# A change to a kernel

A Trainium2 kernel in raw Bass. Each change is traced through the code before it is run; then its result is given, and at the end why.

## The inputs

The reference program's inputs, by name, type and shape:

~~~text
x: float32 [128, 64, 128]
ctx_1024: float32 [128, 64, 128]
mask_1x1xSxS2_if1: int32 [1, 1, 64, 64]
mask_BxS2_if1: int32 [128, 64]
g_xattn: float32 [4]
g_ffn: float32 [4]
L0_xattn_Wq: float32 [128, 128]
L0_xattn_Wk: float32 [128, 128]
L0_xattn_Wv: float32 [128, 128]
L0_xattn_Wp: float32 [128, 128]
L0_xattn_bp: float32 [128]
L0_ffn_ln_gamma: float32 [128]
L0_ffn_ln_beta: float32 [128]
L0_ffn_router_w: float32 [8, 128]
L0_ffn_gate_up_w: float32 [8, 768, 128]
L0_ffn_down_w: float32 [8, 128, 384]
L0_ffn_shared_gate_up_w: float32 [256, 128]
L0_ffn_shared_down_w: float32 [128, 128]
L1_xattn_Wq: float32 [128, 128]
L1_xattn_bq: float32 [128]
L1_xattn_Wk: float32 [128, 128]
L1_xattn_bk: float32 [128]
L1_xattn_Wv: float32 [128, 128]
L1_xattn_bv: float32 [128]
L1_xattn_Wo: float32 [128, 128]
L1_xattn_bo: float32 [128]
L1_ffn_gate_w: float32 [8, 128]
L1_ffn_gate_b: float32 [8]
L1_ffn_rms_w: float32 [8]
L1_ffn_w1: float32 [8, 128, 256]
L1_ffn_b1: float32 [8, 256]
L1_ffn_w2: float32 [8, 256, 128]
L1_ffn_b2: float32 [8, 128]
L2_xattn_w_q: float32 [128, 128]
L2_xattn_w_k: float32 [128, 128]
L2_xattn_w_v: float32 [128, 128]
L2_xattn_w_o: float32 [128, 128]
L2_ffn_weight: float32 [128, 128]
L2_ffn_bias: float32 [128]
L3_xattn_Wq: float32 [16, 128, 8]
L3_xattn_bq: float32 [16, 8]
L3_xattn_Wk: float32 [16, 128, 8]
L3_xattn_bk: float32 [16, 8]
L3_xattn_Wv: float32 [16, 128, 8]
L3_xattn_bv: float32 [16, 8]
L3_xattn_Wo: float32 [128, 128]
L3_xattn_bo: float32 [128]
L3_ffn_router_w: float32 [8, 128]
L3_ffn_w1: float32 [8, 512, 128]
L3_ffn_b1: float32 [8, 512]
L3_ffn_w2: float32 [8, 128, 512]
L3_ffn_b2: float32 [8, 128]
~~~

## The kernel

This version passes the check below. Parts that the changes do not touch are left out, as marked.

~~~python
from contextlib import ExitStack
import numpy as np
import concourse.bass as bass
from concourse import mybir
F32 = mybir.dt.float32
F16 = mybir.dt.float16
BF16 = mybir.dt.bfloat16
F8 = mybir.dt.float8e4
I32 = mybir.dt.int32
ALU = mybir.AluOpType
ACT = mybir.ActivationFunctionType
AX = mybir.AxisListType.X
P = 128
BATCH, SEQ, D = 128, 64, 128
H, DH = 16, 8
TOK = BATCH * SEQ
TILES = TOK // P
LT = 4
CW = LT * P
CHUNKS = TILES // LT
NP = CHUNKS + 1
PAIRS = H // 2
SLOTS = DH + 1
HW = PAIRS * SLOTS
E = 8
EPS = 1e-5
NEG = 1e9
ATTN_SCALE = 1.0 / float(np.sqrt(np.float32(DH)))
GROUPS = {0: [3] * E + [1], 1: [2 * E], 3: [4] * E}
ROUTED = {0: E, 3: E}
K0 = 4
N_CONST = 16
N_INIT = 17
RSTEPS = {0: 22, 1: 13, 3: 21}
REXP = {0: (2, 18), 1: (7,), 3: (2,)}
QUSES = [5, 3, 3, 3]
def program(nc, a, out):
    with ExitStack() as ctx:
        def sb(name, shape, dt=F32):
            return ctx.enter_context(nc.sbuf_tensor(name, shape, dt))
        def psum(name, width):
            return ctx.enter_context(nc.psum_tensor(name, [P, width], F32))
        sems = {}
        def sem(name):
            sems[name] = ctx.enter_context(nc.semaphore(name))
            return sems[name]
# ... lines 47 to 79 left out
        rows = sb("rows", [1, 4, D])
        ones = sb("ones", [E, P])
# ... lines 82 to 107 left out
        psY = psum("psY", 512)
# ... lines 109 to 112 left out
        const_in, x_in, ctx_in, kexp_in, v2_in = map(sem, ("const_in", "x_in", "ctx_in", "kexp_in", "v2_in"))
# ... lines 114 to 119 left out
        s_ps, s_masked, s_neg, s_max, s_sub, p_ok, t_ps, phi_ok, plo_ok, pv_ps, rd_ok, att_ok = map(
            sem, ("s_ps", "s_masked", "s_neg", "s_max", "s_sub", "p_ok", "t_ps", "phi_ok", "plo_ok",
                  "pv_ps", "rd_ok", "att_ok"))
        at_ps, at_sb, y_ps, x_up = map(sem, ("at_ps", "at_sb", "y_ps", "x_up"))
        m_ok, m_keep = map(sem, ("m_ok", "m_keep"))
        FF = {}
# ... lines 126 to 130 left out
        CREDITED = [plo_ok, s_sub, s_masked, t_ps, pv_ps, att_ok, at_ps, at_sb, y_ps, x_up, s_ps,
# ... lines 132 to 134 left out
        def val(i, u, per, plus):
            return per * u + plus if i is None else i * (2 * per) + (per * u + plus)
        def barrier(e, n):
            e.drain().then_inc(phase_done, 1)
            e.wait_ge(phase_done, 5 * (n + 1))
        def xs(i, u, t, n=1):
            if i is None:
                return x_sb[:, (u * LT + t) * D:(u * LT + t + n) * D]
            return x_sb[:, bass.ds(i * (2 * CW) + (u * LT + t) * D, n * D)]
        def qbase(lay):
            return NP * sum(QUSES[:lay])
        def keep_of(lay, tile, u, s):
            m = tile[:, 0, 0:1, :] if lay == 1 else tile[:, u % 2, s:s + 1, :]
            return m.broadcast_to([P, H, SEQ])
        def v3(ap, n):
            return ap.rearrange("p (a b) -> p a b", a=n)
        block = ctx.enter_context(nc.Block())
        @block.sync
        def _(sp):
            nconst = [0]
            def load(dst, src, s=const_in, **kw):
                sp.dma_start(dst, src, **kw).then_inc(s, 16)
                nconst[0] += s is const_in
# ... lines 158 to 173 left out
            def attention(lay):
                load(w_att[:, 0:6 if lay == 0 else 4, :], a[f"watt{lay}"], watt_in)
                if lay != 2:
                    load(w_ffn[:, 0:a[f"wffn{lay}"].shape[1]], a[f"wffn{lay}"], wffn_in, max_dma_last_dim=8192)
                def ctx_load(i, u):
                    if i is None:
                        src = a["ctxT"][:, u * CW:(u + 1) * CW]
                    else:
                        src = a["ctxT"][:, bass.ds(sp.snap(i * (2 * CW) + u * CW), CW)]
                        sp.wait_ge(vlo_ok, val(i, u - 1, 1, lay * NP + 1))
                    sp.dma_start(ctxT[:, u % 2, :], src).then_inc(ctx_in, 16)
                def spread(i, u):
                    b = u % 2
                    if lay == 0:
                        sp.wait_ge(kt_ok, val(i, u, 1, 1))
                    else:
                        sp.wait_ge(q_ev, val(i, u, QUSES[lay], qbase(lay) + 1))
                    for h in range(H):
                        sp.dma_start(kexp[DH * h:DH * h + DH, b, h, :], kT[DH * h:DH * h + DH, :]).then_inc(kexp_in, 16)
                    sp.wait_ge(vlo_ok, val(i, u, 1, lay * NP + 1))
                    for part in range(2):
                        for half in range(2):
                            for e in range(2):
                                sp.dma_start(
                                    v2[64 * e:64 * e + 64, b, :, part, 2 * half + e, 0:64],
                                    v16[64 * half:64 * half + 64, part, :].rearrange(
                                        "p (t f) -> p t f", t=LT)[:, :, 64 * e:64 * e + 64]).then_inc(v2_in, 16)
                def masks(i, u):
                    at = slice(0, LT) if i is None else bass.ds(sp.snap(i * (2 * LT) + u * LT), LT)
                    sp.wait_ge(m_ok, val(i, u, 1, 1))
                    for b in range(2):
                        src = a["mask_bk"][:, b, at, :]
                        sp.dma_start(m_int[b * SEQ:(b + 1) * SEQ, :, :], src.broadcast_to([SEQ, LT, SEQ])).then_inc(mask_in, 16)
                def prepare(i, u):
                    if lay == 2:
                        masks(i, u)
                    spread(i, u)
                ctx_load(None, 0)
                sp.wait_ge(ctx_in, 16 * (lay * (NP + 1) + 1))
                ctx_load(None, 1)
                prepare(None, 0)
                with sp.Fori(0, CHUNKS // 2) as i:
                    for u in range(2):
                        prepare(i, u + 1)
                        ctx_load(i, u + 2)
                sp.wait_ge(kexp_in, 16 * H * NP * (lay + 1))
                sp.wait_ge(v2_in, 128 * NP * (lay + 1))
                sp.wait_ge(ctx_in, 16 * (NP + 1) * (lay + 1))
            for lay in range(4):
                attention(lay)
# ... lines 224 to 229 left out
        def _(pool):
# ... lines 231 to 234 left out
            def fill(ap, v):
                e.memset(ap, v).then_inc(init, 1)
                n_init[0] += 1
# ... lines 238 to 251 left out
            def ln(ph, i, u):
                n = val(i, u, 1, ph * NP + 1)
                e.wait_ge(ln_mv, n)
                e.tensor_tensor(ve[:, :], mv[:, :, 1], eps[:, :], ALU.add).then_inc(ln_eps, 1)
                e.wait_ge(ln_eps, n)
                e.tensor_tensor(rstd[:, :], ve[:, :], mhalf[:, :], ALU.pow).then_inc(ln_rstd, 1)
                if ph == 1:
                    n = val(i, u, 1, 1)
                    e.wait_ge(ln2_mv, n)
                    e.tensor_tensor(ve[:, :], mv[:, :, 1], eps[:, :], ALU.add).then_inc(ln2_eps, 1)
                    e.wait_ge(ln2_eps, n)
                    e.tensor_tensor(rstd[:, :], ve[:, :], mhalf[:, :], ALU.pow).then_inc(ln2_rstd, 1)
            def rope(i, u, k, dst, cos, sin, done, j):
                e.wait_ge(q_ev, val(i, u, 5, j + 2))
                e.tensor_tensor(dst, dst, cos, ALU.mult).then_inc(rope1, 1)
                rot = kv_rot[:, :].rearrange("p (a b) -> p a b", b=cos.shape[-1])
                e.tensor_tensor(rot, rot, sin, ALU.mult).then_inc(rope1, 1)
                e.wait_ge(rope1, val(i, u, 4, 2 * k + 2))
                e.tensor_tensor(dst, dst, rot, ALU.add).then_inc(done, 1)
            def rope_k(i, u):
                rope(i, u, 0, v3(kT[:, :], 8), cosk[:, :].rearrange("p (a b) -> p a b", a=1).broadcast_to([P, 8, SEQ]),
                     sink[:, :].rearrange("p (a b) -> p a b", a=1).broadcast_to([P, 8, SEQ]), kt_ok, 0)
            def rope_v(i, u):
                rope(i, u, 1, v3(v32[:, :], LT), cosv[:, :].rearrange("p (a b) -> p a b", a=1).broadcast_to([P, LT, D]),
                     sinv[:, :].rearrange("p (a b) -> p a b", a=1).broadcast_to([P, LT, D]), v32_ok, 2)
            def v_low(lay, i, u):
                e.wait_ge(vhi_ok, val(i, u, 1, lay * NP + 1))
                e.tensor_tensor(v16[:, 1, :], v32[:, :], v16[:, 0, :], ALU.subtract).then_inc(vlo_ok, 1)
            def mask_add(lay, i, u, s):
                k = keep_of(lay, negm, u, s)
                e.wait_ge(s_masked, val(i, u, LT, s + 1 + K0 + (lay - 1) * TILES))
                e.tensor_tensor(sc[:, s % 2], sc[:, s % 2], k, ALU.add).then_inc(s_neg, 1)
            def attention(lay):
                ln(2 * lay, None, 0)
                if lay == 0:
                    rope_k(None, 0)
                    rope_v(None, 0)
                v_low(lay, None, 0)
                with e.Fori(0, CHUNKS // 2) as i:
                    for u in range(2):
                        masked = lay in (1, 2)
                        ln(2 * lay, i, u + 1)
                        if masked:
                            mask_add(lay, i, u, 0)
                            mask_add(lay, i, u, 1)
                            mask_add(lay, i, u, 2)
                        if lay == 0:
                            rope_k(i, u + 1)
                            rope_v(i, u + 1)
                        v_low(lay, i, u + 1)
                        if masked:
                            mask_add(lay, i, u, 3)
            def route1(i, u):
                f = FF[1]
                e.wait_ge(f["r_seq"], val(i, u, RSTEPS[1], 3))
                e.tensor_tensor(rs[:, 1, :], rs[:, 0, :], eps1[:, :], ALU.add).then_inc(f["r_act"], 1)
                e.wait_ge(f["r_act"], val(i, u, 2, 1))
                e.tensor_tensor(rs[:, 2, :], rs[:, 1, :], mhalf[:, :], ALU.pow).then_inc(f["r_act"], 1)
            def feed_forward(lay):
                ln(2 * lay + 1, None, 0)
                if lay == 1:
                    route1(None, 0)
                with e.Fori(0, CHUNKS // 2) as i:
                    for u in range(2):
                        ln(2 * lay + 1, i, u + 1)
                        if lay == 1:
                            route1(i, u + 1)
# ... lines 319 to 324 left out
        def _(act):
# ... lines 326 to 329 left out
            def xt(ph, i, u):
                n = val(i, u, 1, ph * NP + 1)
                e.wait_ge(xt_ps, n)
                lay = ph // 2
                if i is not None or u >= 2:
                    if ph % 2 == 0:
                        e.wait_ge(q_ps, val(i, u - 1, QUSES[lay], qbase(lay)))
                    else:
                        e.wait_ge(FF[lay]["up_ps"], val(i, u - 1, sum(GROUPS[lay]), K0))
                if ph == 1:
                    e.activation(xT[:, u % 2, :], psX[:, :], ACT.Identity, bias=vec[:, 7:8], scale=vec[:, 6:7]).then_inc(xt_sb, 1)
                else:
                    e.activation(xT[:, u % 2, :], psX[:, :], ACT.Copy).then_inc(xt_sb, 1)
            def q_use(lay, i, u, j, dst, done=None, **kw):
                e.wait_ge(q_ps, val(i, u, QUSES[lay], qbase(lay) + j + 1))
                ins = e.activation(dst, psQ[:, :], ACT.Identity, **kw)
                ins.then_inc(q_ev, 1)
                return ins
            def k_out(lay, i, u):
                n0 = lay * NP
                if i is not None or u + n0 > 0:
                    e.wait_ge(kexp_in, val(i, u, 16 * H, 16 * H * n0))
                if i is not None or u >= 2:
                    e.wait_ge(s_ps, val(i, u - 1, LT, K0 + lay * TILES))
                kw = {} if lay in (0, 2) else {"bias": vec[:, (1 if lay == 1 else 4):(2 if lay == 1 else 5)]}
                q_use(lay, i, u, 0, kT[:, :], **kw)
                if lay == 0:
                    if i is not None or u > 0:
                        e.wait_ge(v32_ok, val(i, u, 1, 0))
                    q_use(lay, i, u, 1, kv_rot[:, :])
            def v_out(lay, i, u):
                n0 = lay * NP
                if i is not None or u + n0 > 0:
                    e.wait_ge(vlo_ok, val(i, u, 1, n0))
                j = 2 if lay == 0 else 1
                q_use(lay, i, u, j, v32[:, :])
                if lay == 0:
                    e.wait_ge(kt_ok, val(i, u, 1, 1))
                    q_use(lay, i, u, j + 1, kv_rot[:, :])
            def v_high(lay, i, u):
                n0 = lay * NP
                if lay == 0:
                    e.wait_ge(v32_ok, val(i, u, 1, 1))
                else:
                    e.wait_ge(q_ev, val(i, u, QUSES[lay], qbase(lay) + 2))
                if i is not None or u + n0 > 0:
                    e.wait_ge(v2_in, val(i, u, 128, 128 * n0))
                if i is not None or u >= 2:
                    e.wait_ge(pv_ps, val(i, u - 1, LT, K0 + lay * TILES))
                e.activation(v16[:, 0, :], v32[:, :], ACT.Copy).then_inc(vhi_ok, 1)
            def q_out(lay, i, u):
                if i is not None or u >= 2:
                    e.wait_ge(s_ps, val(i, u - 1, LT, K0 + lay * TILES))
                kw = {} if lay in (0, 2) else {"bias": vec[:, (8 if lay == 1 else 9):(9 if lay == 1 else 10)]}
                q_use(lay, i, u, QUSES[lay] - 1, qT[:, u % 2, :], scale=ATTN_SCALE, **kw)
            def exps(lay, i, u, s):
                e.wait_ge(s_sub, val(i, u, LT, K0 + lay * TILES + s + 1))
                e.activation(sc[:, s % 2], sc[:, s % 2], ACT.Exp).then_inc(p_ok, 1)
            def p_high(lay, i, u, s):
                e.wait_ge(t_ps, val(i, u, LT, K0 + lay * TILES + s + 1))
                e.wait_ge(pv_ps, val(i, u, LT, K0 + lay * TILES + s - 1))
                e.activation(pT[:, s % 2, 0, :], psT[:, :], ACT.Copy).then_inc(phi_ok, 1)
            def at_out(lay, i, u):
                e.wait_ge(at_ps, val(i, u, 1, K0 + lay * CHUNKS + 1))
                e.wait_ge(y_ps, val(i, u, 1, K0 + lay * CHUNKS))
                kw = {} if lay in (0, 2) else {"bias": vec[:, (2 if lay == 1 else 5):(3 if lay == 1 else 6)]}
                e.activation(aT[:, :], psX[:, :], ACT.Identity, **kw).then_inc(at_sb, 1)
            def attention(lay):
                k_out(lay, None, 0)
                v_out(lay, None, 0)
                v_high(lay, None, 0)
                xt(2 * lay, None, 0)
                q_out(lay, None, 0)
                with e.Fori(0, CHUNKS // 2) as i:
                    for u in range(2):
                        exps(lay, i, u, 0)
                        k_out(lay, i, u + 1)
                        p_high(lay, i, u, 0)
                        exps(lay, i, u, 1)
                        v_out(lay, i, u + 1)
                        p_high(lay, i, u, 1)
                        exps(lay, i, u, 2)
                        v_high(lay, i, u + 1)
                        xt(2 * lay, i, u + 1)
                        p_high(lay, i, u, 2)
                        exps(lay, i, u, 3)
                        q_out(lay, i, u + 1)
                        p_high(lay, i, u, 3)
                        at_out(lay, i, u)
            def route_exp(lay, i, u, which):
                f = FF[lay]
                e.wait_ge(f["r_seq"], val(i, u, RSTEPS[lay], REXP[lay][which]))
                src, dst = (3, 4) if lay == 1 else ((0, 1), (8, 9))[which]
                e.activation(rt[:, dst, :], rt[:, src, :], ACT.Exp, scale=2.0 * float(np.sqrt(E)) if lay == 1 else 1.0)\
                    .then_inc(f["r_exp"], 1)
            def comb_t(i, u):
                f = FF[3]
                e.wait_ge(f["cT_ps"], val(i, u, 1, K0 + 1))
                if i is not None or u >= 2:
                    e.wait_ge(f["g_done"], val(i, u - 1, E + 1, K0))
                e.activation(combT[:, u % 2, :], psX[0:E, :], ACT.Copy).then_inc(f["cT_sb"], 1)
# ... lines 431 to 474 left out
        def _(pe):
# ... lines 476 to 478 left out
            def ln_t(ph, i, u):
                n = val(i, u, 1, ph * NP + 1)
                e.wait_ge(ln_xn, n)
                if ph % 2 == 0 and (i is not None or u > 0):
                    e.wait_ge(at_sb, val(i, u - 1, 1, K0 + (ph // 2) * CHUNKS))
                if ph % 2 == 1 and (i is not None or u > 0):
                    e.wait_ge(xt_sb, val(i, u, 1, ph * NP))
                    if ph == 7:
                        e.wait_ge(FF[3]["cT_sb"], val(i, u, 1, 0))
                for t in range(LT):
                    m = e.transpose(psX[:, t * P:(t + 1) * P], xn[:, t, :], ident[:, :])
                m.then_inc(xt_ps, 1)
            def q_free(lay, i, u, j):
                n0 = qbase(lay) + j
                if i is not None or QUSES[lay] * u + n0 > 0:
                    e.wait_ge(q_ev, val(i, u, QUSES[lay], n0))
            def k_proj(lay, i, u):
                e.wait_ge(ctx_in, val(i, u, 16, 16 * (lay * (NP + 1) + 1)))
                for j, w in enumerate((1, 4) if lay == 0 else (1,)):
                    q_free(lay, i, u, j)
                    e.matmul(psQ[:, :], w_att[:, w, :], ctxT[:, u % 2, :], start=True, stop=True).then_inc(q_ps, 1)
            def v_proj(lay, i, u):
                for j, w in enumerate((2, 5) if lay == 0 else (2,)):
                    q_free(lay, i, u, j + (2 if lay == 0 else 1))
                    for t in range(LT):
                        m = e.matmul(psQ[:, t * D:(t + 1) * D], ctxT[:, u % 2, t * P:(t + 1) * P], w_att[:, w, :],
                                     start=True, stop=True)
                    m.then_inc(q_ps, 1)
            def q_proj(lay, i, u):
                e.wait_ge(xt_sb, val(i, u, 1, 2 * lay * NP + 1))
                q_free(lay, i, u, QUSES[lay] - 1)
                e.matmul(psQ[:, :], w_att[:, 0, :], xT[:, u % 2, :], start=True, stop=True).then_inc(q_ps, 1)
            def scores(lay, i, u, s):
                b = u % 2
                if s == 0:
                    e.wait_ge(kexp_in, val(i, u, 16 * H, 16 * H * (lay * NP + 1)))
                    e.wait_ge(q_ev, val(i, u, QUSES[lay], qbase(lay) + QUSES[lay]))
                if lay in (1, 2):
                    e.wait_ge(s_masked, val(i, u, LT, K0 + (lay - 1) * TILES + s))
                else:
                    e.wait_ge(s_sub, val(i, u, LT, K0 + lay * TILES + s))
                for k in range(2):
                    for half in range(2):
                        c = s * P + half * SEQ
                        m = e.matmul(psS[64 * half:64 * half + 64, 512 * k:512 * k + 512], qT[:, b, c:c + SEQ],
                                     kexp[:, b, 8 * k:8 * k + 8, c:c + SEQ], start=True, stop=True)
                m.then_inc(s_ps, 1)
            def p_turn(lay, i, u, s):
                e.wait_ge(p_ok, val(i, u, LT, lay * TILES + s + 1))
                e.wait_ge(plo_ok, val(i, u, LT, lay * TILES + s + K0))
                for r in range(PAIRS):
                    m = e.transpose(psT[:, r * P:(r + 1) * P], sc[:, s % 2, 2 * r:2 * r + 2, :].rearrange("p a b -> p (a b)"), ident[:, :])
                m.then_inc(t_ps, 1)
            def weigh(lay, i, u, s):
                b = u % 2
                if s == 0:
                    e.wait_ge(v2_in, val(i, u, 128, 128 * (lay * NP + 1)))
                e.wait_ge(plo_ok, val(i, u, LT, lay * TILES + s + 1 + K0))
                e.wait_ge(att_ok, val(i, u, LT, lay * TILES + s + K0))
                for r in range(PAIRS):
                    for n, (pp, vp) in enumerate(((0, 0), (0, 1), (1, 0))):
                        v = v2[:, b, s, vp, :, :].rearrange("p c (l r) -> p c l r", r=PAIRS)[:, :, :, r]
                        m = e.matmul(psO[:, 36 * r:36 * r + 36], pT[:, s % 2, pp, r * P:(r + 1) * P], v,
                                     start=(n == 0), stop=(n == 2))
                m.then_inc(pv_ps, 1)
            def out_proj(lay, i, u):
                e.wait_ge(att_ok, val(i, u, LT, lay * TILES + LT + K0))
                e.wait_ge(xt_sb, val(i, u + 1, 1, 2 * lay * NP + 1))
                for t in range(LT):
                    m = e.transpose(psX[:, t * P:(t + 1) * P], attn[:, t, :], ident[:, :])
                m.then_inc(at_ps, 1)
                e.wait_ge(at_sb, val(i, u, 1, lay * CHUNKS + 1 + K0))
                e.wait_ge(x_up, val(i, u, 1, lay * CHUNKS + K0))
                for t in range(LT):
                    if lay != 2:
                        e.matmul(psY[:, t * D:(t + 1) * D], ones[0:1, :], rows[0:1, lay, :], start=True, stop=False)
                    m = e.matmul(psY[:, t * D:(t + 1) * D], aT[:, t * P:(t + 1) * P], w_att[:, 3, :],
                                 start=(lay == 2), stop=True)
                m.then_inc(y_ps, 1)
            def attention(lay):
                e.wait_ge(watt_in, 16 * (lay + 1))
                k_proj(lay, None, 0)
                v_proj(lay, None, 0)
                ln_t(2 * lay, None, 0)
                q_proj(lay, None, 0)
                with e.Fori(0, CHUNKS // 2) as i:
                    for u in range(2):
                        scores(lay, i, u, 0)
                        k_proj(lay, i, u + 1)
                        scores(lay, i, u, 1)
                        p_turn(lay, i, u, 0)
                        v_proj(lay, i, u + 1)
                        scores(lay, i, u, 2)
                        p_turn(lay, i, u, 1)
                        ln_t(2 * lay, i, u + 1)
                        weigh(lay, i, u, 0)
                        scores(lay, i, u, 3)
                        p_turn(lay, i, u, 2)
                        q_proj(lay, i, u + 1)
                        weigh(lay, i, u, 1)
                        p_turn(lay, i, u, 3)
                        weigh(lay, i, u, 2)
                        weigh(lay, i, u, 3)
                        out_proj(lay, i, u)
            def router(lay, i, u):
                f = FF[lay]
                e.wait_ge(xt_sb, val(i, u, 1, (2 * lay + 1) * NP + 1))
                if i is not None or u > 0:
                    e.wait_ge(f["r_seq"], val(i, u - 1, RSTEPS[lay], REXP[lay][0]))
                w = {0: 0, 1: 1, 3: 2}[lay]
                for t in range(LT):
                    m = e.matmul(psQ[:, t * E:(t + 1) * E], xT[:, u % 2, t * P:(t + 1) * P], rw[:, w, :],
                                 start=True, stop=True)
                m.then_inc(f["r_ps"], 1)
            def comb_t(i, u):
                f = FF[3]
                e.wait_ge(f["r_seq"], val(i, u, RSTEPS[3], RSTEPS[3]))
                e.wait_ge(xt_sb, val(i, u, 1, 7 * NP + 1))
                for t in range(LT):
                    m = e.transpose(psX[0:E, t * P:(t + 1) * P], comb[:, u % 2, t * E:(t + 1) * E], ident[:, :])
                m.then_inc(f["cT_ps"], 1)
# ... lines 600 to 603 left out
                    def quant_out(i, u):
                        e.wait_ge(q16_ok, val(i, u, 1, 1 + K0))
                        e.wait_ge(f16_ok, val(i, u, 1, K0))
                        for t in range(LT):
                            m = e.matmul(psY[:, t * D:(t + 1) * D], xq16[:, u % 2, t * P:(t + 1) * P], wq16[:, :],
                                         start=True, stop=True)
                        m.then_inc(f_ps, 1)
# ... lines 611 to 692 left out
        def _(dve):
# ... lines 694 to 715 left out
            e.wait_ge(wq_ok, 7)
            e.tensor_tensor(wq16[:, :], full, half, ALU.add).then_inc(wq_ok, 1)
            def ln(ph, i, u):
                n = val(i, u, 1, ph * NP + 1)
                for t in range(LT):
                    m = e.bn_stats(st[:, t, :], xs(i, u, t))
                e.drain()
                for t in range(LT):
                    m = e.bn_aggr(mv[:, t, :], st[:, t, :])
                m.then_inc(ln_mv, 1)
                e.wait_ge(ln_rstd, n)
                e.wait_ge(ln_mv, n)
                if i is not None or ph * NP + u > 0:
                    e.wait_ge(xt_ps, val(i, u, 1, ph * NP))
                for t in range(LT):
                    m = e.tensor_scalar(xn[:, t, :], xs(i, u, t), mv[:, t, 0:1], rstd[:, t:t + 1], ALU.subtract, ALU.mult)
                if ph != 1:
                    m.then_inc(ln_xn, 1)
                    return
                e.drain()
                for t in range(LT):
                    m = e.bn_stats(st[:, t, :], xn[:, t, :])
                e.drain()
                for t in range(LT):
                    m = e.bn_aggr(mv[:, t, :], st[:, t, :])
                m.then_inc(ln2_mv, 1)
                e.wait_ge(ln2_rstd, val(i, u, 1, 1))
                e.wait_ge(ln2_mv, val(i, u, 1, 1))
                for t in range(LT):
                    m = e.tensor_scalar(xn[:, t, :], xn[:, t, :], mv[:, t, 0:1], rstd[:, t:t + 1], ALU.subtract, ALU.mult)
                m.then_inc(ln_xn, 1)
            def over_keys(col):
                return col.rearrange("p (a b) -> p a b", b=1).broadcast_to([P, H, SEQ])
            def mask_mult(lay, i, u, s):
                e.wait_ge(s_ps, val(i, u, LT, K0 + lay * TILES + s + 1))
                e.wait_ge(t_ps, val(i, u, LT, K0 + lay * TILES + s - 1))
                if lay == 2 and s == 0:
                    e.wait_ge(m_keep, val(i, u, 1, 1))
                e.tensor_tensor(sc[:, s % 2], v3(psS[:, :], H), keep_of(lay, keep, u, s), ALU.mult)\
                    .then_inc(s_masked, 1)
            def shift(lay, i, u, s):
                n = val(i, u, LT, lay * TILES + s + 1)
                if lay in (1, 2):
                    e.wait_ge(s_neg, val(i, u, LT, (lay - 1) * TILES + s + 1))
                    src = sc[:, s % 2]
                else:
                    e.wait_ge(s_ps, val(i, u, LT, K0 + lay * TILES + s + 1))
                    e.wait_ge(t_ps, val(i, u, LT, K0 + lay * TILES + s - 1))
                    src = v3(psS[:, :], H)
                e.tensor_reduce(mx[:, :], src, AX, ALU.max).then_inc(s_max, 1)
                e.wait_ge(s_max, n)
                e.tensor_tensor(sc[:, s % 2], src, over_keys(mx[:, :]), ALU.subtract).then_inc(s_sub, 1)
            def p_low(lay, i, u, s):
                e.wait_ge(phi_ok, val(i, u, LT, lay * TILES + s + 1))
                e.wait_ge(pv_ps, val(i, u, LT, K0 + lay * TILES + s - 1))
                e.tensor_tensor(pT[:, s % 2, 1, :], psT[:, :], pT[:, s % 2, 0, :], ALU.subtract).then_inc(plo_ok, 1)
            def normalise(lay, i, u, s):
                e.wait_ge(pv_ps, val(i, u, LT, K0 + lay * TILES + s + 1))
                if s == 0:
                    e.wait_ge(at_ps, val(i, u, 1, K0 + lay * CHUNKS))
                o = psO[:, 0:288].rearrange("p (r h e l) -> p r h e l", r=PAIRS, h=2, e=2)
                for half in range(2):
                    rows_ = slice(64 * half, 64 * half + 64)
                    m = e.reciprocal(rden[rows_, :].rearrange("p (r e) -> p r e", e=2), o[rows_, :, half, :, DH])
                m.then_inc(rd_ok, 1)
                e.wait_ge(rd_ok, val(i, u, LT, lay * TILES + s + 1))
                for half in range(2):
                    rows_ = slice(64 * half, 64 * half + 64)
                    m = e.tensor_tensor(
                        attn[rows_, s, :].rearrange("p (r e d) -> p r e d", r=PAIRS, e=2), o[rows_, :, half, :, 0:DH],
                        rden[rows_, :].rearrange("p (r e o) -> p r e o", r=PAIRS, e=2).broadcast_to([64, PAIRS, 2, DH]),
                        ALU.mult)
                m.then_inc(att_ok, 1)
            def x_update(lay, i, u):
                e.wait_ge(y_ps, val(i, u, 1, K0 + lay * CHUNKS + 1))
                e.scalar_tensor_tensor(xs(i, u, 0, LT), psY[:, :], tg[:, lay:lay + 1], xs(i, u, 0, LT),
                                       ALU.mult, ALU.add).then_inc(x_up, 1)
            def masks(i, u):
                e.wait_ge(mask_in, val(i, u, 32, 32))
                e.tensor_scalar(keep[:, u % 2], m_int[:, :, :], 0.0, None, ALU.not_equal).then_inc(m_keep, 1)
                e.tensor_scalar(negm[:, u % 2], m_int[:, :, :], 0.0, -NEG, ALU.is_equal, ALU.mult).then_inc(m_ok, 1)
            def attention(lay):
                masked = lay in (1, 2)
                if lay == 2:
                    masks(None, 0)
                ln(2 * lay, None, 0)
                with e.Fori(0, CHUNKS // 2) as i:
                    for u in range(2):
                        if masked:
                            mask_mult(lay, i, u, 0)
                        ln(2 * lay, i, u + 1)
                        shift(lay, i, u, 0)
                        if masked:
                            mask_mult(lay, i, u, 1)
                        if lay == 2:
                            masks(i, u + 1)
                        p_low(lay, i, u, 0)
                        shift(lay, i, u, 1)
                        for s in (2, 3):
                            if masked:
                                mask_mult(lay, i, u, s)
                                p_low(lay, i, u, s - 1)
                                normalise(lay, i, u, s - 2)
                                shift(lay, i, u, s)
                            else:
                                shift(lay, i, u, s)
                                p_low(lay, i, u, s - 1)
                                normalise(lay, i, u, s - 2)
                        p_low(lay, i, u, 3)
                        normalise(lay, i, u, 2)
                        normalise(lay, i, u, 3)
                        x_update(lay, i, u)
            def r4(k):
                return rt[:, k, :].rearrange("p (t x) -> p t x", t=LT)
            def over(col):
                return col.rearrange("p (a b) -> p a b", b=1).broadcast_to([P, LT, E])
            def vec8(k):
                return rbc[:, k:k + 1, :].broadcast_to([P, LT, E])
            def logits():
                return psQ[:, 0:LT * E].rearrange("p (t x) -> p t x", t=LT)
# ... lines 836 to 839 left out
                def step(fn, *args):
                    if not first[0]:
                        e.wait_ge(f["r_seq"], val(i, u, total, k[0]))
                    first[0] = False
                    fn(*args).then_inc(f["r_seq"], 1)
                    k[0] += 1
# ... lines 846 to 887 left out
                def step(fn, *args):
                    if not first[0]:
                        e.wait_ge(f["r_seq"], val(i, u, total, k[0]))
                    first[0] = False
                    fn(*args).then_inc(f["r_seq"], 1)
                    k[0] += 1
# ... lines 894 to 944 left out
                def hidden(i, u, hb):
                    n = u * nb + hb
                    e.wait_ge(f["act_ok"], val(i, u, nb, K0 + hb + 1))
                    e.wait_ge(f["dn_ps"], val(i, u, nb, K0 + hb - 4))
                    e.tensor_tensor(hbuf[:, n % 5, :], psU[2 * (n % 2) + 1], sg[:, n % 2, :], ALU.mult)\
                        .then_inc(f["h_ok"], 1)
# ... lines 951 to 1018 left out
def kernel(**inputs):
    import concourse.bacc as bacc
    from concourse.bass_utils import run_bass_kernel_spmd
    def arr(name):
        return np.asarray(inputs[name])
    def t(name):
        return arr(name).T
# ... lines 1026 to 1032 left out
    def stack(*ms):
        return np.stack(ms, axis=1)
    arrays = {
# ... lines 1036 to 1039 left out
        "cosv": np.tile(cos[:, order], (2, 1)), "sinv": np.tile(sin[:, order], (2, 1)),
# ... lines 1041 to 1064 left out
    def heads(name):
        return arr(name).transpose(1, 0, 2).reshape(D, D)
    arrays["watt3"] = stack(heads("L3_xattn_Wq"), heads("L3_xattn_Wk"), heads("L3_xattn_Wv")[:, order], arr("L3_xattn_Wo"))
    def down(w):
        e, h, d = w.shape
        return w.reshape(e, h // P, P, d).transpose(2, 0, 1, 3).reshape(P, -1)
# ... lines 1071 to 1078 left out
    for name, v in arrays.items():
        v = np.ascontiguousarray(v)
        feeds[f"in_{name}"] = v
        aps[name] = nc.dram_tensor(f"in_{name}", v.shape, mybir.dt.from_np(v.dtype), kind="ExternalInput").ap()
    out = nc.dram_tensor("out_x", (TOK, D), F32, kind="ExternalOutput").ap()
# ... lines 1084 to 1087 left out
~~~

## The check

Each version is built for the chip and then run in the instruction-level simulator with its race detector on. The run must end, and the outputs must be finite and agree with the reference within bounds. A version can fail by a data race, a semaphore race, a deadlock, NaN or inf, wrong values, a read of memory that it has not written, or a refusal by the build. The simulator fills memory that was never written with NaN and refuses most reads of bytes that still belong to an earlier tile.

## Change 1, to the kernel above

~~~diff
--- before.py
+++ after.py
@@ -19,6 +19,9 @@
 CW = LT * P
 CHUNKS = TILES // LT
 NP = CHUNKS + 1
+NK = CHUNKS + 2
+NS = TILES + 2
+NT = TILES + 1
 PAIRS = H // 2
 SLOTS = DH + 1
 HW = PAIRS * SLOTS
@@ -142,7 +145,9 @@
                 return x_sb[:, (u * LT + t) * D:(u * LT + t + n) * D]
             return x_sb[:, bass.ds(i * (2 * CW) + (u * LT + t) * D, n * D)]
         def qbase(lay):
-            return NP * sum(QUSES[:lay])
+            return NP * sum(QUSES[:lay]) + (lay + 1 if lay else 0)
+        def ahead(u, s, by):
+            return u + (s + by) // LT, (s + by) % LT
         def keep_of(lay, tile, u, s):
             m = tile[:, 0, 0:1, :] if lay == 1 else tile[:, u % 2, s:s + 1, :]
             return m.broadcast_to([P, H, SEQ])
@@ -182,7 +187,7 @@
                         src = a["ctxT"][:, bass.ds(sp.snap(i * (2 * CW) + u * CW), CW)]
                         sp.wait_ge(vlo_ok, val(i, u - 1, 1, lay * NP + 1))
                     sp.dma_start(ctxT[:, u % 2, :], src).then_inc(ctx_in, 16)
-                def spread(i, u):
+                def spread_k(i, u):
                     b = u % 2
                     if lay == 0:
                         sp.wait_ge(kt_ok, val(i, u, 1, 1))
@@ -190,6 +195,8 @@
                         sp.wait_ge(q_ev, val(i, u, QUSES[lay], qbase(lay) + 1))
                     for h in range(H):
                         sp.dma_start(kexp[DH * h:DH * h + DH, b, h, :], kT[DH * h:DH * h + DH, :]).then_inc(kexp_in, 16)
+                def spread_v(i, u):
+                    b = u % 2
                     sp.wait_ge(vlo_ok, val(i, u, 1, lay * NP + 1))
                     for part in range(2):
                         for half in range(2):
@@ -204,19 +211,22 @@
                     for b in range(2):
                         src = a["mask_bk"][:, b, at, :]
                         sp.dma_start(m_int[b * SEQ:(b + 1) * SEQ, :, :], src.broadcast_to([SEQ, LT, SEQ])).then_inc(mask_in, 16)
-                def prepare(i, u):
-                    if lay == 2:
-                        masks(i, u)
-                    spread(i, u)
                 ctx_load(None, 0)
                 sp.wait_ge(ctx_in, 16 * (lay * (NP + 1) + 1))
                 ctx_load(None, 1)
-                prepare(None, 0)
+                spread_k(None, 0)
+                if lay == 2:
+                    masks(None, 0)
+                spread_v(None, 0)
+                spread_k(None, 1)
                 with sp.Fori(0, CHUNKS // 2) as i:
                     for u in range(2):
-                        prepare(i, u + 1)
+                        if lay == 2:
+                            masks(i, u + 1)
+                        spread_v(i, u + 1)
                         ctx_load(i, u + 2)
-                sp.wait_ge(kexp_in, 16 * H * NP * (lay + 1))
+                        spread_k(i, u + 2)
+                sp.wait_ge(kexp_in, 16 * H * NK * (lay + 1))
                 sp.wait_ge(v2_in, 128 * NP * (lay + 1))
                 sp.wait_ge(ctx_in, 16 * (NP + 1) * (lay + 1))
             for lay in range(4):
@@ -279,28 +289,33 @@
                 e.tensor_tensor(v16[:, 1, :], v32[:, :], v16[:, 0, :], ALU.subtract).then_inc(vlo_ok, 1)
             def mask_add(lay, i, u, s):
                 k = keep_of(lay, negm, u, s)
-                e.wait_ge(s_masked, val(i, u, LT, s + 1 + K0 + (lay - 1) * TILES))
+                e.wait_ge(s_masked, val(i, u, LT, s + 1 + K0 + (lay - 1) * NS))
                 e.tensor_tensor(sc[:, s % 2], sc[:, s % 2], k, ALU.add).then_inc(s_neg, 1)
             def attention(lay):
+                masked = lay in (1, 2)
+                if lay == 0:
+                    rope_k(None, 0)
                 ln(2 * lay, None, 0)
                 if lay == 0:
-                    rope_k(None, 0)
                     rope_v(None, 0)
                 v_low(lay, None, 0)
+                if lay == 0:
+                    rope_k(None, 1)
+                if masked:
+                    mask_add(lay, None, 0, 0)
+                    mask_add(lay, None, 0, 1)
                 with e.Fori(0, CHUNKS // 2) as i:
                     for u in range(2):
-                        masked = lay in (1, 2)
                         ln(2 * lay, i, u + 1)
-                        if masked:
-                            mask_add(lay, i, u, 0)
-                            mask_add(lay, i, u, 1)
-                            mask_add(lay, i, u, 2)
                         if lay == 0:
-                            rope_k(i, u + 1)
                             rope_v(i, u + 1)
-                        v_low(lay, i, u + 1)
-                        if masked:
-                            mask_add(lay, i, u, 3)
+                        for s in range(LT):
+                            if s == 1:
+                                v_low(lay, i, u + 1)
+                            if masked:
+                                mask_add(lay, i, *ahead(u, s, 2))
+                        if lay == 0:
+                            rope_k(i, u + 2)
             def route1(i, u):
                 f = FF[1]
                 e.wait_ge(f["r_seq"], val(i, u, RSTEPS[1], 3))
@@ -346,11 +361,11 @@
                 ins.then_inc(q_ev, 1)
                 return ins
             def k_out(lay, i, u):
-                n0 = lay * NP
+                n0 = lay * NK
                 if i is not None or u + n0 > 0:
                     e.wait_ge(kexp_in, val(i, u, 16 * H, 16 * H * n0))
                 if i is not None or u >= 2:
-                    e.wait_ge(s_ps, val(i, u - 1, LT, K0 + lay * TILES))
+                    e.wait_ge(s_ps, val(i, u - 1, LT, K0 + lay * NS))
                 kw = {} if lay in (0, 2) else {"bias": vec[:, (1 if lay == 1 else 4):(2 if lay == 1 else 5)]}
                 q_use(lay, i, u, 0, kT[:, :], **kw)
                 if lay == 0:
@@ -379,14 +394,14 @@
                 e.activation(v16[:, 0, :], v32[:, :], ACT.Copy).then_inc(vhi_ok, 1)
             def q_out(lay, i, u):
                 if i is not None or u >= 2:
-                    e.wait_ge(s_ps, val(i, u - 1, LT, K0 + lay * TILES))
+                    e.wait_ge(s_ps, val(i, u - 1, LT, K0 + lay * NS))
                 kw = {} if lay in (0, 2) else {"bias": vec[:, (8 if lay == 1 else 9):(9 if lay == 1 else 10)]}
                 q_use(lay, i, u, QUSES[lay] - 1, qT[:, u % 2, :], scale=ATTN_SCALE, **kw)
             def exps(lay, i, u, s):
-                e.wait_ge(s_sub, val(i, u, LT, K0 + lay * TILES + s + 1))
+                e.wait_ge(s_sub, val(i, u, LT, K0 + lay * NS + s + 1))
                 e.activation(sc[:, s % 2], sc[:, s % 2], ACT.Exp).then_inc(p_ok, 1)
             def p_high(lay, i, u, s):
-                e.wait_ge(t_ps, val(i, u, LT, K0 + lay * TILES + s + 1))
+                e.wait_ge(t_ps, val(i, u, LT, K0 + lay * NT + s + 1))
                 e.wait_ge(pv_ps, val(i, u, LT, K0 + lay * TILES + s - 1))
                 e.activation(pT[:, s % 2, 0, :], psT[:, :], ACT.Copy).then_inc(phi_ok, 1)
             def at_out(lay, i, u):
@@ -400,22 +415,27 @@
                 v_high(lay, None, 0)
                 xt(2 * lay, None, 0)
                 q_out(lay, None, 0)
+                k_out(lay, None, 1)
+                exps(lay, None, 0, 0)
+                exps(lay, None, 0, 1)
+                p_high(lay, None, 0, 0)
                 with e.Fori(0, CHUNKS // 2) as i:
                     for u in range(2):
-                        exps(lay, i, u, 0)
-                        k_out(lay, i, u + 1)
-                        p_high(lay, i, u, 0)
-                        exps(lay, i, u, 1)
-                        v_out(lay, i, u + 1)
-                        p_high(lay, i, u, 1)
-                        exps(lay, i, u, 2)
-                        v_high(lay, i, u + 1)
-                        xt(2 * lay, i, u + 1)
-                        p_high(lay, i, u, 2)
-                        exps(lay, i, u, 3)
-                        q_out(lay, i, u + 1)
-                        p_high(lay, i, u, 3)
-                        at_out(lay, i, u)
+                        for s in range(LT):
+                            if s == 1:
+                                v_high(lay, i, u + 1)
+                            p_high(lay, i, *ahead(u, s, 1))
+                            exps(lay, i, *ahead(u, s, 2))
+                            if s == 0:
+                                if u == 1:
+                                    at_out(lay, i, 0)
+                                v_out(lay, i, u + 1)
+                                xt(2 * lay, i, u + 1)
+                            if s == 1:
+                                q_out(lay, i, u + 1)
+                            if s == 3:
+                                k_out(lay, i, u + 2)
+                    at_out(lay, i, 1)
             def route_exp(lay, i, u, which):
                 f = FF[lay]
                 e.wait_ge(f["r_seq"], val(i, u, RSTEPS[lay], REXP[lay][which]))
@@ -511,12 +531,12 @@
             def scores(lay, i, u, s):
                 b = u % 2
                 if s == 0:
-                    e.wait_ge(kexp_in, val(i, u, 16 * H, 16 * H * (lay * NP + 1)))
+                    e.wait_ge(kexp_in, val(i, u, 16 * H, 16 * H * (lay * NK + 1)))
                     e.wait_ge(q_ev, val(i, u, QUSES[lay], qbase(lay) + QUSES[lay]))
                 if lay in (1, 2):
-                    e.wait_ge(s_masked, val(i, u, LT, K0 + (lay - 1) * TILES + s))
+                    e.wait_ge(s_masked, val(i, u, LT, K0 + (lay - 1) * NS + s))
                 else:
-                    e.wait_ge(s_sub, val(i, u, LT, K0 + lay * TILES + s))
+                    e.wait_ge(s_sub, val(i, u, LT, K0 + lay * NS + s))
                 for k in range(2):
                     for half in range(2):
                         c = s * P + half * SEQ
@@ -524,8 +544,8 @@
                                      kexp[:, b, 8 * k:8 * k + 8, c:c + SEQ], start=True, stop=True)
                 m.then_inc(s_ps, 1)
             def p_turn(lay, i, u, s):
-                e.wait_ge(p_ok, val(i, u, LT, lay * TILES + s + 1))
-                e.wait_ge(plo_ok, val(i, u, LT, lay * TILES + s + K0))
+                e.wait_ge(p_ok, val(i, u, LT, lay * NS + s + 1))
+                e.wait_ge(plo_ok, val(i, u, LT, lay * NT + s + K0))
                 for r in range(PAIRS):
                     m = e.transpose(psT[:, r * P:(r + 1) * P], sc[:, s % 2, 2 * r:2 * r + 2, :].rearrange("p a b -> p (a b)"), ident[:, :])
                 m.then_inc(t_ps, 1)
@@ -533,7 +553,7 @@
                 b = u % 2
                 if s == 0:
                     e.wait_ge(v2_in, val(i, u, 128, 128 * (lay * NP + 1)))
-                e.wait_ge(plo_ok, val(i, u, LT, lay * TILES + s + 1 + K0))
+                e.wait_ge(plo_ok, val(i, u, LT, lay * NT + s + 1 + K0))
                 e.wait_ge(att_ok, val(i, u, LT, lay * TILES + s + K0))
                 for r in range(PAIRS):
                     for n, (pp, vp) in enumerate(((0, 0), (0, 1), (1, 0))):
@@ -541,19 +561,21 @@
                         m = e.matmul(psO[:, 36 * r:36 * r + 36], pT[:, s % 2, pp, r * P:(r + 1) * P], v,
                                      start=(n == 0), stop=(n == 2))
                 m.then_inc(pv_ps, 1)
-            def out_proj(lay, i, u):
+            def out_turn(lay, i, u):
                 e.wait_ge(att_ok, val(i, u, LT, lay * TILES + LT + K0))
                 e.wait_ge(xt_sb, val(i, u + 1, 1, 2 * lay * NP + 1))
                 for t in range(LT):
                     m = e.transpose(psX[:, t * P:(t + 1) * P], attn[:, t, :], ident[:, :])
                 m.then_inc(at_ps, 1)
+            def out_proj(lay, i, u):
                 e.wait_ge(at_sb, val(i, u, 1, lay * CHUNKS + 1 + K0))
                 e.wait_ge(x_up, val(i, u, 1, lay * CHUNKS + K0))
+                if lay != 2:
+                    e.matmul(psY[:, :], ones[0:1, :], rows[0:1, lay:lay + 1, :].broadcast_to([1, LT, D]),
+                             start=True, stop=False, skip_group_check=True)
                 for t in range(LT):
-                    if lay != 2:
-                        e.matmul(psY[:, t * D:(t + 1) * D], ones[0:1, :], rows[0:1, lay, :], start=True, stop=False)
                     m = e.matmul(psY[:, t * D:(t + 1) * D], aT[:, t * P:(t + 1) * P], w_att[:, 3, :],
-                                 start=(lay == 2), stop=True)
+                                 start=(lay == 2), stop=True, skip_group_check=True)
                 m.then_inc(y_ps, 1)
             def attention(lay):
                 e.wait_ge(watt_in, 16 * (lay + 1))
@@ -561,25 +583,29 @@
                 v_proj(lay, None, 0)
                 ln_t(2 * lay, None, 0)
                 q_proj(lay, None, 0)
+                k_proj(lay, None, 1)
+                scores(lay, None, 0, 0)
+                scores(lay, None, 0, 1)
+                p_turn(lay, None, 0, 0)
                 with e.Fori(0, CHUNKS // 2) as i:
                     for u in range(2):
-                        scores(lay, i, u, 0)
-                        k_proj(lay, i, u + 1)
-                        scores(lay, i, u, 1)
-                        p_turn(lay, i, u, 0)
-                        v_proj(lay, i, u + 1)
-                        scores(lay, i, u, 2)
-                        p_turn(lay, i, u, 1)
-                        ln_t(2 * lay, i, u + 1)
-                        weigh(lay, i, u, 0)
-                        scores(lay, i, u, 3)
-                        p_turn(lay, i, u, 2)
-                        q_proj(lay, i, u + 1)
-                        weigh(lay, i, u, 1)
-                        p_turn(lay, i, u, 3)
-                        weigh(lay, i, u, 2)
-                        weigh(lay, i, u, 3)
-                        out_proj(lay, i, u)
+                        for s in range(LT):
+                            scores(lay, i, *ahead(u, s, 2))
+                            p_turn(lay, i, *ahead(u, s, 1))
+                            if s == 0:
+                                if u == 1:
+                                    out_turn(lay, i, 0)
+                                v_proj(lay, i, u + 1)
+                                ln_t(2 * lay, i, u + 1)
+                            weigh(lay, i, u, s)
+                            if s == 0 and u == 1:
+                                out_proj(lay, i, 0)
+                            if s == 1:
+                                q_proj(lay, i, u + 1)
+                            if s == 3:
+                                k_proj(lay, i, u + 2)
+                    out_turn(lay, i, 1)
+                    out_proj(lay, i, 1)
             def router(lay, i, u):
                 f = FF[lay]
                 e.wait_ge(xt_sb, val(i, u, 1, (2 * lay + 1) * NP + 1))
@@ -747,26 +773,26 @@
             def over_keys(col):
                 return col.rearrange("p (a b) -> p a b", b=1).broadcast_to([P, H, SEQ])
             def mask_mult(lay, i, u, s):
-                e.wait_ge(s_ps, val(i, u, LT, K0 + lay * TILES + s + 1))
-                e.wait_ge(t_ps, val(i, u, LT, K0 + lay * TILES + s - 1))
+                e.wait_ge(s_ps, val(i, u, LT, K0 + lay * NS + s + 1))
+                e.wait_ge(t_ps, val(i, u, LT, K0 + lay * NT + s - 1))
                 if lay == 2 and s == 0:
                     e.wait_ge(m_keep, val(i, u, 1, 1))
                 e.tensor_tensor(sc[:, s % 2], v3(psS[:, :], H), keep_of(lay, keep, u, s), ALU.mult)\
                     .then_inc(s_masked, 1)
             def shift(lay, i, u, s):
-                n = val(i, u, LT, lay * TILES + s + 1)
+                n = val(i, u, LT, lay * NS + s + 1)
                 if lay in (1, 2):
-                    e.wait_ge(s_neg, val(i, u, LT, (lay - 1) * TILES + s + 1))
+                    e.wait_ge(s_neg, val(i, u, LT, (lay - 1) * NS + s + 1))
                     src = sc[:, s % 2]
                 else:
-                    e.wait_ge(s_ps, val(i, u, LT, K0 + lay * TILES + s + 1))
-                    e.wait_ge(t_ps, val(i, u, LT, K0 + lay * TILES + s - 1))
+                    e.wait_ge(s_ps, val(i, u, LT, K0 + lay * NS + s + 1))
+                    e.wait_ge(t_ps, val(i, u, LT, K0 + lay * NT + s - 1))
                     src = v3(psS[:, :], H)
                 e.tensor_reduce(mx[:, :], src, AX, ALU.max).then_inc(s_max, 1)
                 e.wait_ge(s_max, n)
                 e.tensor_tensor(sc[:, s % 2], src, over_keys(mx[:, :]), ALU.subtract).then_inc(s_sub, 1)
             def p_low(lay, i, u, s):
-                e.wait_ge(phi_ok, val(i, u, LT, lay * TILES + s + 1))
+                e.wait_ge(phi_ok, val(i, u, LT, lay * NT + s + 1))
                 e.wait_ge(pv_ps, val(i, u, LT, K0 + lay * TILES + s - 1))
                 e.tensor_tensor(pT[:, s % 2, 1, :], psT[:, :], pT[:, s % 2, 0, :], ALU.subtract).then_inc(plo_ok, 1)
             def normalise(lay, i, u, s):
@@ -799,32 +825,29 @@
                 if lay == 2:
                     masks(None, 0)
                 ln(2 * lay, None, 0)
+                for s in range(2):
+                    if masked:
+                        mask_mult(lay, None, 0, s)
+                    shift(lay, None, 0, s)
+                p_low(lay, None, 0, 0)
                 with e.Fori(0, CHUNKS // 2) as i:
                     for u in range(2):
-                        if masked:
-                            mask_mult(lay, i, u, 0)
-                        ln(2 * lay, i, u + 1)
-                        shift(lay, i, u, 0)
-                        if masked:
-                            mask_mult(lay, i, u, 1)
                         if lay == 2:
                             masks(i, u + 1)
-                        p_low(lay, i, u, 0)
-                        shift(lay, i, u, 1)
-                        for s in (2, 3):
+                        for s in range(LT):
                             if masked:
-                                mask_mult(lay, i, u, s)
-                                p_low(lay, i, u, s - 1)
-                                normalise(lay, i, u, s - 2)
-                                shift(lay, i, u, s)
+                                mask_mult(lay, i, *ahead(u, s, 2))
                             else:
-                                shift(lay, i, u, s)
-                                p_low(lay, i, u, s - 1)
-                                normalise(lay, i, u, s - 2)
-                        p_low(lay, i, u, 3)
-                        normalise(lay, i, u, 2)
-                        normalise(lay, i, u, 3)
-                        x_update(lay, i, u)
+                                shift(lay, i, *ahead(u, s, 2))
+                            if s == 0:
+                                ln(2 * lay, i, u + 1)
+                            p_low(lay, i, *ahead(u, s, 1))
+                            normalise(lay, i, u, s)
+                            if masked:
+                                shift(lay, i, *ahead(u, s, 2))
+                            if s == 1 and u == 1:
+                                x_update(lay, i, 0)
+                    x_update(lay, i, 1)
             def r4(k):
                 return rt[:, k, :].rearrange("p (t x) -> p t x", t=LT)
             def over(col):
~~~

### Trace

1. Hunks in the diff's order.
 - Constants `NK`, `NS`, `NT`.
 - `qbase` gains `lay + 1` for layers above 0. `ahead` is new.
 - Sync: `spread` splits into `spread_k` (kexp, kexp_in) and `spread_v` (v2, v2_in). K runs one chunk further ahead.
 - Pool: `rope_k` runs a chunk further ahead, and `mask_add` two tiles ahead (s_masked, s_neg, sc).
 - Activation: new bases for s_ps, s_sub, t_ps, kexp_in. `exps` runs two tiles ahead and `p_high` one. `at_out(0)` moves into u=1, s=0.
 - PE: new bases. `out_proj` splits into `out_turn` (psX, at_ps) and `out_proj` (psY, y_ps), with one wide bias matmul.
 - PE loop: scores two ahead, p_turn one ahead, weigh at s.
 - DVE: new bases. The prologue makes two shifts and one p_low. Masked and unmasked loops order `shift` differently, and `x_update(0)` moves to u=1, s=1.

2. Do the new bases match the counts? Scores, shifts and exps run 2 + TILES times a layer, which is NS. p_turn, p_high and p_low run 1 + TILES times, which is NT. `weigh` and `normalise` stay at TILES. spread_k runs 2 + CHUNKS times, which is NK. The extra K pass adds two psQ uses in layer 0 and one in each later layer. So the layer starts are 5NP+2, 8NP+3 and 11NP+4, exactly the new `qbase(1)`, `qbase(2)`, `qbase(3)`. The counts agree.

3. Is the psQ order still k, v, q per chunk? PE issues k0 v0 q0 k1, then v(u+1), q(u+1), k(u+2). Activation evacuates in the same order. `q_free` waits for all earlier q_ev, so psQ is not overwritten early.

4. Can kexp of chunk u be overwritten by chunk u+2 while scores read it? `k_out(u+2)` waits s_ps at K0 + lay*NS + 4(u+1), so every score of chunk u is done. `spread_k(u+2)` waits on q_ev (or kt_ok) after that. kT is protected by the kexp_in wait. Closed.

5. ctxT: `ctx_load(u+2)` waits vlo_ok for chunk u+1, after both projections of chunk u. `k_proj(None, 1)` waits 16*(lay*(NP+1)+2), matching the second load. The last K chunk is CHUNKS+1, and loads cover 0..CHUNKS+1. Closed.

6. Layer 0 rope: kv_rot is shared. `k_out(u)` waits v32_ok ≥ u and `v_out(u)` waits kt_ok ≥ u+1. Pool runs rope_k0, rope_v0, rope_k1, rope_v1, so the rope1 targets 2, 4, 6, 8 are met in order.

7. sc, psS and psT: the write of sc for tile n waits t_ps = K0 + lay*NT + n - 1, meaning tile n-2 has been turned. Scores of tile n wait until tile n-1 has left psS. p_turn waits p_low of tile n-1. pT reuse waits pv_ps for tile n-2. No unordered pair appears here.

8. Bias matmul: the moving operand is [1, 4, 128], 512 fp32 columns, one psY bank. The Trainium skill, in its PSUM page, says the first matmul clears written bits over the bank, and later ones without that flag accumulate where the bit is set. The bias sets all 512 columns, then each quarter accumulates once. Values stay right.

9. Does layer 0 progress around the moved output step? At u=1, s=0:
 - DVE: shift(1,2), ln(2), p_low(1,1), normalise(1,0).
 - PE: scores(1,2), p_turn(1,1), out_turn(0), v_proj(2), ln_t(2), weigh(1,0).
 - Activation: p_high(1,1), exps(1,2), at_out(0).
 
 shift(1,2) needs only scores(1,2) and the turn of (1,0), so exps(1,2) runs, then at_out(0) once out_turn(0) is done. That releases ln_t(2), whose wait is `at_sb` at `val(i, u - 1, 1, K0 + ...)`, i.e. 2i+1+K0. Layer 0 proceeds. At the loop's end out_turn(1), at_out(1), out_proj(1) and x_update(1) follow one another without a cycle.

10. Does the same hold in layer 1, where `masked` is true? DVE at u=1, s=0 is now mask_mult(1,2), ln(2), p_low(1,1), normalise(1,0) and only then `if masked: shift(lay, i, *ahead(u, s, 2))`, that is shift(1,2). Pool's mask_add(1,2) is not the obstacle; the shift's place is.

11. Follow i=0 with layer-relative counts, credits removed.
 - Activation reaches exps(1,2) and waits s_sub ≥ 4+2+1 = 7. Earlier shifts give 6: two in the prologue and four in u=0. The seventh is shift(1,2).
 - DVE stands before it at normalise(1,0), which waits pv_ps ≥ 5. u=0 gave 4. The fifth is weigh(1,0).
 - PE stands before that weigh at ln_t(2): phase 2 is even, so it waits at_sb ≥ 1. The first increment is at_out(0).
 - Activation places at_out(0) after exps(1,2).
 
 This is a closed ring: exps(1,2) → shift(1,2) → normalise(1,0) → weigh(1,0) → ln_t(2) → at_out(0) → exps(1,2).

12. Can a credit break the ring? The credit lines are partly left out, but each of these waits carries K0 itself: `K0 + lay * NS + s + 1`, `K0 + lay * TILES + s + 1`, `K0 + (ph // 2) * CHUNKS`. The same base with +1 in `out_proj` means this chunk's own at_out, so K0 stands for the credit and leaves no slack. The extra layer 0 counts are absorbed by NS, while at_sb and pv_ps gain no extras.

13. Can an engine step past its blocked wait? Each wait sits in its engine's own instruction stream, and at_out, weigh and shift are issued only behind it. ln(2) on DVE needs xt_ps of ln_t(1), already done, so it blocks nothing. The stop is independent of timing.

14. Was this absent before? The earlier PE ran ln_t(u+1) with the previous chunk's out_proj long issued, and at_out closed its own chunk, so no exps of the next chunk stood before it. The ring is new.

15. Remaining places. Layer 2 masks: keep and negm of parity (u+1)%2 were last used by tile (u-1,3), whose shift waited s_neg, so reuse is ordered. attn rewriting by normalise(u,0) waits at_ps of the previous chunk. psX is handed over by xt_sb and at_sb.

16. Weighing: layer 0 shows no race or wrong count in the printed lines, and layer 1 meets a certain ring at its first u=1, s=0. The run is forecast to stop there in a deadlock, before any output comparison.

Verdict before the run: it deadlocks (chance of passing: 3 in 100).

### Result

The version deadlocked.

~~~text
DeadlockException: Deadlock detected!
simulate(): machine quiescent with 15 timeline(s) still parked — deadlock:
  Core 0: DVE waits for PE, PE waits for ACT, ACT waits for DVE.
  The program has branches, so an instruction said to be still to come may never run.
  Core 0: DVE is stuck at I-8073 (RegisterAlu, just before kernel.py:805): pv_ps (Sem136) is 72 and must be >= 73. PE I-4101 (Matmult, kernel.py:561) adds 1 on each pass of its loop, and PE is stuck in that loop at I-4297; 23 more instructions would add to it.
  Core 0: PE is stuck at I-4297 (Matmult, kernel.py:509): at_sb (Sem140) is 20 and must be >= 21. ACT I-1777 (Activation, kernel.py:411) would add 1, but comes 3 instructions after I-1770, where ACT is stuck; 5 more instructions would add to it.
  Core 0: ACT is stuck at I-1770 (Activation, kernel.py:402): s_sub (Se
~~~

## Trying a fix

Step 11 found this ring. Layer 1 places it: pv_ps 72 against 73, at_sb 20 against 21, ACT held at exps on s_sub, where the message is cut. A repair must issue masked shift before normalise, as the unmasked branch does, keeping at_out in place.

~~~diff
--- before.py
+++ after.py
@@ -843,7 +843,7 @@
                                 ln(2 * lay, i, u + 1)
                             p_low(lay, i, *ahead(u, s, 1))
-                            normalise(lay, i, u, s)
                             if masked:
                                 shift(lay, i, *ahead(u, s, 2))
+                            normalise(lay, i, u, s)
                             if s == 1 and u == 1:
                                 x_update(lay, i, 0)
~~~

shift(1,2) then needs only mask_add(1,2), so exps(1,2), at_out(0), ln_t(2), weigh(1,0) and normalise(1,0) follow in turn. No semaphore count or buffer changes, and mask_add(u,3) behind v_low gets its vhi_ok without any later normalise. The remaining risk is in layers 1 to 3, which the stop kept unrun: a race over layer 2's masks or at a layer's first tiles. The printed waits appear to order both, so a pass is likely. Chance of passing: 85 in 100.

The patched version passed the check.

The run confirms that issuing the masked `shift` first cures the ring; the version was not run on a chip. Nothing of the change is undone, but `normalise` now queues behind `shift` and its `s_neg` wait. Not "must": `at_out(0)` before `exps(1,2)` also cuts it. Not "needs only mask_add(1,2)": `p_low(1,1)` stands ahead, waiting `phi_ok`. Layer 1 was not "unrun": it had reached its second chunk.

## Why change 1 failed

Each engine issues its own stream in order, so a blocked wait also holds back every increment queued behind it. Before the change `at_out` closed its own chunk, ahead of any exps of the next. Layer 0 escapes because its `shift` stands before `normalise`. A chip would hang too: the Trainium skill's page on debugging hangs names unsatisfiable semaphore waits as a cause.

The trace in hindsight. Step 11 decided it, and steps 9 and 10 rightly set layer 0 apart from the masked order of `shift`. Step 12 settled the credit without the left-out lines, and the value 20 at at_sb bears it out. The bias matmul of step 8, the mask reuse of step 15 and the ordering in steps 4 to 7 were not tested alone; the patched version leaves those lines as they are and passed the check.

To carry over. When the work of a software pipeline is reordered on one or more engines, write each engine's order for one trip of every branch (masked and unmasked alike) and follow each wait to the instruction that increments it, looking for a ring through work queued in front of that instruction.
